# A change to a kernel

A Trainium2 kernel in raw Bass for eight cores. Each change is traced through the code before it is run; then its result is given, and at the end why.

## The inputs

From the reference program:

~~~python
kernel_name = 'mk_macaron_d2_jaxref_r8_b60e42'
~~~

The reference program's inputs, by name, type and shape, before any split over the cores:

~~~text
L0_attn_x: float32 [16, 256, 128]
L0_attn_w_qkv: float32 [6, 128, 384]
L0_attn_w_out: float32 [6, 128, 128]
L0_attn_b_out: float32 [6, 128]
L0_attn_gamma: float32 [6, 128]
L0_attn_beta: float32 [6, 128]
L0_ffn_gate_w: float32 [8, 128]
L0_ffn_w_gate: float32 [8, 64, 128]
L0_ffn_w_up: float32 [8, 64, 128]
L0_ffn_w_down: float32 [8, 128, 64]
L1_attn_W_in: float32 [128, 512]
L1_attn_conv_k: float32 [4, 1, 256]
L1_attn_conv_b: float32 [256]
L1_attn_W_xproj: float32 [256, 48]
L1_attn_W_dt: float32 [16, 256]
L1_attn_b_dt: float32 [256]
L1_attn_A_log: float32 [256, 16]
L1_attn_D: float32 [256]
L1_attn_W_out: float32 [256, 128]
L1_ffn_wqkv: float32 [2, 128, 1536]
L1_ffn_q_scale: float32 [2, 64]
L1_ffn_k_scale: float32 [2, 64]
L1_ffn_wo: float32 [2, 512, 128]
L1_ffn_ln_g: float32 [2, 128]
L1_ffn_ln_b: float32 [2, 128]
L1_ffn_w1: float32 [2, 128, 682]
L1_ffn_b1: float32 [2, 682]
L1_ffn_w2: float32 [2, 341, 128]
L1_ffn_b2: float32 [2, 128]
~~~

## The kernel

This version passes the check below. Parts that the changes do not touch are left out, as marked.

~~~python
from contextlib import ExitStack
import numpy as np
import concourse.bass as bass
from concourse import mybir
FP32 = mybir.dt.float32
BF16 = mybir.dt.bfloat16
ALU = mybir.AluOpType
ACT = mybir.ActivationFunctionType
AX = mybir.AxisListType
P = 128
CORES = 8
BATCH, SEQ_LEN, DIM = 16, 256, 128
SEQS = BATCH // CORES
# ... lines 14 to 32 left out
    def sem(self, name):
        kind = name.split("_")[0]
        if kind not in self.sems:
            self.sems[kind], self.sem_stacks[kind] = {}, self.stack.enter_context(ExitStack())
        if name not in self.sems[kind]:
            self.sems[kind][name] = self.sem_stacks[kind].enter_context(self.nc.semaphore(name))
        return self.sems[kind][name]
# ... lines 40 to 64 left out
        at = 0
# ... lines 66 to 74 left out
def place(k):
    nc = k.nc
    k.psum = k.stack.enter_context(nc.psum_tensor("psum", [P, 8, 512], FP32))
# ... lines 78 to 85 left out
    k.rot_cos = k.sbuf("rot_cos", [P, layers * (SEQ_LEN // P), 2, HEAD_DIM])
    k.rot_sin = k.sbuf("rot_sin", [P, layers * (SEQ_LEN // P), 2, HEAD_DIM])
# ... lines 88 to 90 left out
    k.ident, k.loc_wa, k.loc_wf = k.const["ident"], k.const["loc_wa"], k.const["loc_wf"]
# ... lines 92 to 108 left out
def prepare_tables(k, pool, piece, pieces):
# ... lines 110 to 112 left out
    if piece < layers:
        for tab, const, by in ((k.rot_cos, "loc_cos", "loc_scale"), (k.rot_sin, "loc_sin", "loc_scale_swapped")):
            nc.gpsimd.tensor_tensor(tab[:, T * piece:T * (piece + 1)], k.const[const],
                                    k.const[by][:, piece:piece + 1].broadcast_to([P, T, 2, HEAD_DIM]), ALU.mult)
    if piece == 1:
        nc.gpsimd.tensor_copy(k.loc_mask[:], k.const["loc_mask"])
        nc.gpsimd.tensor_copy(k.loc_ident[:], k.ident)
        pool.wait_ge(k.pack_loaded["ssm"], 16)
    if piece >= layers:
        size = 2 * SSM_STATE // (pieces - layers)
        rows = slice((piece - layers) * size, (piece - layers + 1) * size)
        nc.gpsimd.tensor_copy(k.ssm_pick[:, rows, :], k.const["ssm_pick"][:, rows].unsqueeze(2).broadcast_to([P, size, P]))
def keep_warm(k, pe, out, times):
    for _ in range(times):
        k.nc.tensor.matmul(out[:, 0:P], k.ident[:], k.ident[:], start=True, stop=True)
# ... lines 128 to 143 left out
        last = k.nc.vector.bn_stats(b.stats[:, j, :], tile(j))
# ... lines 145 to 148 left out
        last = k.nc.vector.bn_aggr(b.mv[:, j, :], b.stats[:, j, :])
# ... lines 150 to 155 left out
def norm_apply(k, dve, b, t, out, tile, done):
    dve.wait_ge(b.rstd_ready, t + 1)
    for j in range(b.tiles):
        last = k.nc.vector.tensor_scalar(out(j), tile(j), b.mv[:, j, 0:1], b.rstd[:, j:j + 1],
                                         ALU.subtract, ALU.mult)
    last.then_inc(*done)
def moe_stage(k, name, opening=False, follow=None):
    nc, psum, x = k.nc, k.psum, k.x
# ... lines 164 to 167 left out
    W = GT * P
    C = MOE_CHUNKS
    with ExitStack() as mem:
        def sb(n, shape, dtype=FP32):
            return k.sbuf(f"{name}_{n}", shape, dtype, mem)
# ... lines 173 to 181 left out
        first = sb("first", [P, 2, GT])
# ... lines 183 to 190 left out
        hid = sb("hid", [P, 2, W])
# ... lines 192 to 210 left out
        def bank(u): return psum[:, 3 + u, 0:W]
        def onehot_bank(u): return psum[0:EXPERTS, 3 + u, W:2 * W]
        def gate_ps(s): return psum[:, 5 + s, 0:W]
        def up_ps(s): return psum[:, 5 + s, W:2 * W]
        MASK = psum[:, 7, 0:W]
        def tiles(ap, t):
            return ap[:, bass.ts(t, GT), :]
        def transpose_h(pe, t, u):
            pe.wait_ge(h_ready, t + 1)
            for j in range(GT):
                last = nc.tensor.transpose(bank(u)[:, j * P:(j + 1) * P], h[:, u, j, :], k.ident[:])
# ... lines 222 to 228 left out
        def transpose_scaled(pe, t, u):
            pe.wait_ge(hs_ready, t + 1)
            for j in range(GT):
                nc.tensor.transpose(bank(u)[:, j * P:(j + 1) * P], hs[:, u, j, :], k.ident[:])
            for j in range(GT):
                last = nc.tensor.transpose(onehot_bank(u)[:, j * P:(j + 1) * P],
                                           onehot[:, u, j, :], k.ident[:])
# ... lines 236 to 246 left out
        def down(pe, t, u, c):
            pe.wait_ge(hid_ready, C * t + c + 1)
            for j in range(GT):
                last = nc.tensor.matmul(bank(u)[:, j * P:(j + 1) * P], hid[:, c % 2, j * P:(j + 1) * P],
# ... lines 251 to 264 left out
        def normalize(dve, t, u):
            dve.wait_ge(rstd_ready, t + 1)
            for j in range(GT):
                last = nc.vector.tensor_scalar(h[:, u, j, :], x[:, bass.ts(GT * t + j, 1), :], mv[:, u, j, 0:1],
                                               rstd[:, u, j:j + 1], ALU.subtract, ALU.mult)
            last.then_inc(h_ready, 1)
        def choose(dve, t, u):
# ... lines 272 to 275 left out
            nc.vector.tensor_tensor(is_top[:, u], logits,
                                    top[:, u, :].unsqueeze(2).broadcast_to([P, GT, EXPERTS]),
                                    ALU.is_equal).then_inc(front[u], 1)
            dve.wait_ge(front[u], 3)
            nc.vector.tensor_tensor(ranked[:, u], is_top[:, u], rank[:], ALU.mult).then_inc(front[u], 1)
# ... lines 281 to 283 left out
            nc.vector.tensor_tensor(onehot[:, u], ranked[:, u],
                                    first[:, u, :].unsqueeze(2).broadcast_to([P, GT, EXPERTS]), ALU.is_equal)
            dve.wait_ge(tanh_ready, t + 1)
            nc.vector.tensor_scalar(rw[:, u, :], tanh[:, u, :], 0.5, 0.5, ALU.mult, ALU.add).then_inc(front[u], 1)
            dve.wait_ge(front[u], 6)
            for j in range(GT):
                last = nc.vector.tensor_scalar(hs[:, u, j, :], h[:, u, j, :], rw[:, u, j:j + 1], None, ALU.mult)
            last.then_inc(hs_ready, 1)
        def hidden(dve, t, u, c):
            s = c % 2
            dve.wait_ge(silu_ready, C * t + c + 1)
            nc.vector.tensor_tensor(su[:, s, :], silu[:, s, :], up_ps(s), ALU.mult).then_inc(su_ready, 1)
            dve.wait_ge(su_ready, C * t + c + 1)
            dve.wait_ge(mask_in_psum, C * t + c + 1)
            nc.vector.tensor_tensor(hid[:, s, :], su[:, s, :], MASK, ALU.mult).then_inc(hid_ready, 1)
        def add_result(dve, t, u):
            dve.wait_ge(out_ready, t + 1)
            nc.vector.scalar_tensor_tensor(tiles(x, t), bank(u).rearrange("p (j f) -> p j f", f=DIM), 0.5,
                                           tiles(x, t), ALU.mult, ALU.add).then_inc(x_done, 1)
        def copy_hT(act, t, u):
            act.wait_ge(hT_in_psum, t + 1)
            nc.scalar.activation(hT[:, u, :], bank(u), ACT.Copy).then_inc(hT_ready, 1)
# ... lines 306 to 308 left out
        def copy_hsT(act, t, u):
            act.wait_ge(hsT_in_psum, t + 1)
            nc.scalar.activation(hsT[:, u, :], bank(u), ACT.Copy)
            nc.scalar.activation(maskT[:, u, :], onehot_bank(u), ACT.Copy).then_inc(hsT_ready, 1)
# ... lines 313 to 409 left out
def linear_attention_stage(k, name="lin"):
    nc, psum, x, y = k.nc, k.psum, k.x, k.y
# ... lines 412 to 414 left out
    with ExitStack() as mem:
        def sb(n, shape):
            return k.sbuf(f"{name}_{n}", shape, FP32, mem)
# ... lines 418 to 430 left out
        def sem(n):
            return k.sem(f"{name}_{n}")
# ... lines 433 to 444 left out
        def part(s, bank, at, n): return psum[:, 4 * s + bank, at:at + n]
# ... lines 446 to 452 left out
        def unit(l, s): return SEQS * l + s
# ... lines 454 to 457 left out
        def transpose_h(pe, l, s):
            pe.wait_ge(h_ready, unit(l, s) + 1)
            for j in range(T):
                last = nc.tensor.transpose(hT_ps(s)[:, tile(j)], h[:, s, j, :], k.ident[:])
# ... lines 462 to 501 left out
        def inverse_q(dve, l, s):
            dve.wait_ge(exp_q_ready, unit(l, s) + 1)
            nc.vector.reciprocal(inv_q[:, s, :], sum_q[:, s, :]).then_inc(inv_q_ready, 1)
        def inverse_k(dve, l, s):
            dve.wait_ge(exp_k_ready, unit(l, s) + 1)
            nc.vector.reciprocal(inv_k[:, s, :], sum_k[:, s, :]).then_inc(inv_k_ready, 1)
        def scale_WO(dve, l, s):
            dve.wait_ge(inv_q_ready, unit(l, s) + 1)
            nc.vector.tensor_scalar(WO[:, s, :], W_out(l), inv_q[:, s, :], None, ALU.mult).then_inc(WO_ready, 1)
        def scale_q(dve, l, s):
            dve.wait_ge(qo_in_psum, unit(l, s) + 1)
            dve.wait_ge(inv_k_ready, unit(l, s) + 1)
            for j in range(T):
                last = nc.vector.tensor_scalar(qo[:, s, j, :], qo_ps(s)[:, tile(j)], inv_k[:, s, j:j + 1], None, ALU.mult)
# ... lines 516 to 535 left out
        def copy_vT(act, l, s):
            act.wait_ge(v_in_psum, unit(l, s) + 1)
            nc.scalar.activation(vT[:, s, :], v_ps(s), ACT.Copy).then_inc(vT_ready, 1)
        def copy_G(act, l, s):
            act.wait_ge(G_in_psum, unit(l, s) + 1)
            nc.scalar.activation(G[:, s, :], G_ps(s), ACT.Copy).then_inc(G_ready, 1)
        def add_bias(pool, l, s):
            settle(pool, h_ready, unit(l, s) + 1)
            rows = y[:, rows_of(s), :]
            nc.gpsimd.tensor_tensor(rows, rows, bias[:, l:l + 1, :].broadcast_to([P, T, DIM]), ALU.add).then_inc(bias_added, 1)
# ... lines 546 to 624 left out
def state_space(k, name, mem):
    nc, psum, x = k.nc, k.psum, k.x
    GT = SEQ_LEN // P
    GROUPS = TILES // GT
    W = GT * P
    GS = W // SEQ_LEN
    C = SSM_INNER // P
# ... lines 632 to 639 left out
    def sb(n, shape, dtype=FP32):
        return k.sbuf(f"{name}_{n}", shape, dtype, mem)
# ... lines 642 to 690 left out
    FA, FB = psum[:, 0, 0:W], psum[:, 1, 0:W]
    def b_bank(n): return psum[:, 4 + n % 2, 0:W]
    C_BANK = psum[:, 6, 0:W]
    DRIVE_BANK = psum[:, 2, 0:C * W].rearrange("p (c w) -> p c w", c=C)
    WARM_BANK = psum[:, 3, :]
# ... lines 696 to 698 left out
    def y_bank(c): return psum[:, 7, c * W:(c + 1) * W]
# ... lines 700 to 702 left out
    def pe_front(pe, n, t, u):
        if n == 3:
            pe.wait_ge(h_ready, t + 1)
            for j in range(GT):
                last = nc.tensor.transpose(FB[:, j * P:(j + 1) * P], h[:, j, :], k.ident[:])
# ... lines 708 to 744 left out
    def accumulate(pe, t, n, before):
# ... lines 746 to 748 left out
        for c in range(C):
            last = nc.tensor.matmul(y_bank(c), k.ident[:], read[:, n % DEPTH, c, :],
# ... lines 751 to 781 left out
    def dve_front(dve, n, t, u):
# ... lines 783 to 788 left out
        if 5 <= n < 5 + SSM_TAPS:
# ... lines 790 to 792 left out
            for c in range(C):
                src = padded[:, c, :, tap:tap + SEQ_LEN]
                if tap == 0:
                    nc.vector.tensor_scalar(conv[:, c], src, taps[:, c, 0:1], conv_b[:, c:c + 1],
                                            ALU.mult, ALU.add).then_inc(conv_steps, 1)
                else:
                    dve.wait_ge(conv_steps, C * SSM_TAPS * t + C * (tap - 1) + c + 1)
                    nc.vector.scalar_tensor_tensor(conv[:, c], src, taps[:, c, tap:tap + 1], conv[:, c],
                                                   ALU.mult, ALU.add).then_inc(conv_steps, 1)
# ... lines 802 to 811 left out
        if n == 13:
# ... lines 813 to 815 left out
            nc.vector.tensor_tensor(dtu[:, u], dt[:, u], u_act[:, u], ALU.mult).then_inc(dtu_ready, 1)
    def dve_gate(dve, t, u):
        dve.wait_ge(y_added, DEPTH + N * (t + 1))
        for c in range(C):
            last = nc.vector.scalar_tensor_tensor(gated[:, c, :], u_act[:, u, c, :], skip[:, c:c + 1],
                                                  y_bank(c), ALU.mult, ALU.add)
        last.then_inc(y_left, 1)
    def pool_gate(pool, t, u):
        settle(pool, y_left, t + 1)
        nc.gpsimd.tensor_tensor(gated[:], gated[:], z_act[:, u], ALU.mult).then_inc(gated_ready, 1)
# ... lines 826 to 829 left out
    def dve_drive(dve, t, u, n):
# ... lines 831 to 835 left out
        nc.vector.tensor_tensor(drive_of(t, n), dtu[:, u],
                                psum[:, 4 + n % 2:5 + n % 2, 0:W].broadcast_to([P, C, W]), ALU.mult).then_inc(drive_ready, 1)
    def dve_scan(dve, t, n):
# ... lines 839 to 842 left out
        nc.vector.tensor_tensor_scan(state[:, n % DEPTH].rearrange("p c w -> p (c w)"),
                                     decay[:, n % DEPTH].rearrange("p s l -> p (s l)"),
                                     drive_of(t, n).rearrange("p c w -> p (c w)"), 0.0, ALU.mult, ALU.add)\
# ... lines 846 to 863 left out
    def act_front(act, n, t, u):
        if n == 4:
            act.wait_ge(hT_in_psum, t + 1)
            nc.scalar.activation(hT[:], FB, ACT.Copy).then_inc(hT_ready, 1)
        if n == 5:
            act.wait_ge(padding_zero, 1)
            act.wait_ge(xin_in_psum, t + 1)
            for c, bank in enumerate((FA, FB)):
                last = nc.scalar.activation(padded[:, c, :, PAD:PAD + SEQ_LEN],
                                            bank.rearrange("p (q l) -> p q l", l=SEQ_LEN), ACT.Copy)
# ... lines 874 to 880 left out
        if n == 10:
            act.wait_ge(xdbl_in_psum, t + 1)
            nc.scalar.activation(dt_low[:], FA[0:SSM_RANK, :], ACT.Copy)
            nc.scalar.activation(bc[0:64, u, :], FA[0:64, :], ACT.Copy).then_inc(low_ready, 1)
# ... lines 885 to 903 left out
    def act_work(act, t, u, nxt, prev, follow):
        for n in range(N):
            act.wait_ge(c_in_psum, N * t + n + 1)
            act.wait_ge(read_ready, N * t + n + 1)
            nc.scalar.activation(c_row[:, n % DEPTH, :], C_BANK, ACT.Copy).then_inc(c_ready, 1)
# ... lines 909 to 918 left out
    def pool_work(pool, t, u, nxt, prev, follow):
        for n in range(N):
# ... lines 921 to 924 left out
            nc.gpsimd.tensor_tensor(read[:, s], state[:, s],
                                    c_row[:, s:s + 1, :].broadcast_to([P, C, W]), ALU.mult).then_inc(read_ready, 1)
# ... lines 927 to 934 left out
    def prepare_dve(dve):
        nc.vector.memset(padded[:], 0.0).then_inc(padding_zero, 1)
        dve.wait_ge(A_exp_ready, 1)
        nc.vector.tensor_scalar(A[:], A[:], -1.0, None, ALU.mult).then_inc(A_ready, 1)
# ... lines 939 to 941 left out
    def main(follow):
        nonlocal decay, drive, state, c_row, read, gated
        with ExitStack() as work:
            def sb(n, shape):
                return k.sbuf(f"{name}_{n}", shape, FP32, work)
# ... lines 947 to 999 left out
HEADS, HEAD_DIM, WINDOW = 8, 64, 64
INNER = HEADS * HEAD_DIM
# ... lines 1002 to 1004 left out
def local_attention(k, name, mem):
    nc, psum, x, y = k.nc, k.psum, k.x, k.y
    T = SEQ_LEN // P
    LAYERS = k.shapes["loc_wa"][1]
    HP = HEADS // 2
    HALF = HP // 2
    STEPS = 4
    QK = 2 * INNER
    C = HID_CHUNKS
# ... lines 1014 to 1021 left out
    def sb(n, shape, dtype=FP32):
        return k.sbuf(f"{name}_{n}", shape, dtype, mem)
# ... lines 1024 to 1033 left out
    outer = [NormBuffers(k, f"{name}_outer{s}", f"loc_outer{s}", T, mem) for s in range(SEQS)]
    def sem(n):
        return k.sem(f"loc_{n}")
    edge_zero, x_done = sem("edge_zero"), sem("x_done")
    y_for_attn, y_for_ffn = sem("y_for_attn"), sem("y_for_ffn")
    hT_in_psum, hT_ready = sem("hT_in_psum"), sem("hT_ready")
    v_in_psum, v_ready = sem("v_in_psum"), sem("v_ready")
    def q_and_k(what):
        return sem(f"q_{what}"), sem(f"k_{what}")
    qk_in_psum, square_ready, by_sin_ready = q_and_k("in_psum"), q_and_k("square_ready"), q_and_k("by_sin_ready")
    ss_ready, inv_norm_ready = q_and_k("ss_ready"), q_and_k("inv_norm_ready")
    sum_ready, rot_ready = q_and_k("sum_ready"), q_and_k("rot_ready")
# ... lines 1046 to 1052 stand in the diff
    fhT_in_psum, fhT_ready = sem("fhT_in_psum"), sem("fhT_ready")
    up_done, gelu_ready, hid_ready = sem("up_done"), sem("gelu_ready"), sem("hid_ready")
    ffn_in_psum, bias_added = sem("ffn_in_psum"), sem("bias_added")
    HT = psum[:, 3, 0:SEQ_LEN]
    def qk_bank(j, b): return psum[:, 2 * j + b, :]
    def v_bank(j): return psum[:, j, :]
# ... lines 1059 to 1064 stand in the diff
    def a_ps(s, c): return f_half(s, (2, 3, 1)[c], 0)
    def g_ps(s, c): return f_half(s, (2, 3, 1)[c], 1)
    def unit(l, s): return SEQS * l + s
    def rows_of(s): return slice(T * s, T * (s + 1))
    def after(eng, sem, value):
        if value > 0:
            eng.wait_ge(sem, value)
    def transpose_rows(pe, l, s):
        pe.wait_ge(y_for_attn, unit(l, s) + 1)
        for b in range(2):
            after(pe, qkT_ready[b], T * unit(l, s))
        for j in range(T):
            last = nc.tensor.transpose(HT[:, j * P:(j + 1) * P], y[:, T * s + j, :], k.ident[:])
        last.then_inc(hT_in_psum, 1)
# ... lines 1079 to 1086 left out
    def transpose_qk(pe, l, s, j, b):
# ... lines 1088 to 1093 left out
        for c in range(HP):
            last = nc.tensor.transpose(qkT_bank(j, b)[:, c * P:(c + 1) * P],
                                       qk[:, j, b * INNER + c * P:b * INNER + (c + 1) * P], k.ident[:])
        last.then_inc(qkT_in_psum[b], 1)
    def scores(pe, l, s, half):
        n = unit(l, s)
        if half == 0:
# ... lines 1101 to 1104 left out
            after(pe, oT_ready, 2 * n - 1)
            after(pe, y_for_ffn, n)
        else:
            after(pe, oT_ready, 2 * n)
            after(pe, prob_T_ready, STEPS * n)
        for e in range(2):
            nc.tensor.matmul(score_bank(2 * half + e), ident_bf[:], mask[:], start=True, stop=False, skip_group_check=True)
        W = WINDOW
        blocks = ((slice(0, P), slice(0, P), 0, slice(0, P)),
                  (slice(0, P), slice(P, P + W), 1, slice(P, P + W)),
                  (slice(0, W), slice(P + W, 2 * P), 1, slice(W, P)),
                  (slice(W, P), slice(P + W, 2 * P), 1, slice(P + W, 2 * P)))
        for c in range(HALF):
            for rows, cols, j, keys in blocks:
                for e in range(2):
                    d = slice(HEAD_DIM * e, HEAD_DIM * (e + 1))
                    last = nc.tensor.matmul(score_bank(2 * half + e)[rows, 2 * c * P + cols.start:2 * c * P + cols.stop],
                                            qT[d, s, HALF * half + c, j * P + rows.start:j * P + rows.stop],
                                            kT[d, s, HALF * half + c, keys],
# ... lines 1124 to 1130 stand in the diff
    def weighted(pe, l, s, half):
        n = unit(l, s)
        pe.wait_ge(v_ready, T * (n + 1))
        pe.wait_ge(prob_T_ready, STEPS * n + 2 * half + 2)
        for c in range(HALF):
            for cols, values in ((slice(0, P), v[:, s, 0]), (slice(P, P + WINDOW), v_mid[:, s]),
                                 (slice(P + WINDOW, 2 * P), v[:, s, 1])):
                for e in range(2):
                    head = 2 * (HALF * half + c) + e
                    last = nc.tensor.matmul(
                        o_bank(half)[HEAD_DIM * e:HEAD_DIM * (e + 1), c * SEQ_LEN + cols.start:c * SEQ_LEN + cols.stop],
# ... lines 1142 to 1147 stand in the diff
            for c in range(HP):
                last = nc.tensor.matmul(ATTN[:, j * P:(j + 1) * P], oT[:, c, j * P:(j + 1) * P], w_o(l)[:, c, :],
                                        start=(c == 0), stop=(c == HP - 1))
        last.then_inc(attn_in_psum, 1)
    def shift_rows(pe, l, s):
        pe.wait_ge(y_for_ffn, unit(l, s) + 1)
        if s == 0:
            for b in range(2):
                pe.wait_ge(qkT_ready[b], T * (unit(l, 1) + 1))
        nc.tensor.matmul(shifted_ps(s), shift[:], y[:, rows_of(s), DIM // 2:DIM], start=True, stop=False,
                         skip_group_check=True)
        nc.tensor.matmul(shifted_ps(s)[:, 1:T, :], carry[:], y[:, T * s:T * (s + 1) - 1, DIM // 2:DIM],
                         start=False, stop=True, skip_group_check=True).then_inc(shifted_in_psum, 1)
    def transpose_normed(pe, l, s):
        pe.wait_ge(fh_ready, unit(l, s) + 1)
        for j in range(T):
            last = nc.tensor.transpose(f_half(s, 1, 0)[:, j * P:(j + 1) * P], fh[:, s, j, :], k.ident[:])
        last.then_inc(fhT_in_psum, 1)
    def up(pe, l, s, c):
        pe.wait_ge(fhT_ready, unit(l, s) + 1)
        nc.tensor.matmul(g_ps(s, c), w_1(l)[:, C + c, :], fhT[:, s, :], start=True, stop=True)
        nc.tensor.matmul(a_ps(s, c), w_1(l)[:, c, :], fhT[:, s, :], start=True, stop=True).then_inc(up_done, 1)
    def down(pe, l, s, c):
        pe.wait_ge(hid_ready, C * unit(l, s) + c + 1)
        for j in range(T):
            last = nc.tensor.matmul(f_half(s, 0, 1)[:, j * P:(j + 1) * P], hid[:, s, c, j * P:(j + 1) * P],
# ... lines 1174 to 1177 left out
    def by_head(ap):
        return ap.rearrange("p (h d) -> p h d", d=HEAD_DIM)
    def table(tab, l, j, b, cols):
        return tab[:, T * l + j, b:b + 1, cols].broadcast_to([P, HEADS, cols.stop - cols.start])
    def rotate(dve, l, s, j, b):
        i = T * unit(l, s) + j
        H = HEAD_DIM // 2
        lo, hi = slice(0, H), slice(H, HEAD_DIM)
# ... lines 1186 to 1188 left out
        nc.vector.tensor_tensor(by_head(qk[:, j, b * INNER:(b + 1) * INNER]), raw,
                                table(rot_cos, l, j, b, slice(0, HEAD_DIM)), ALU.mult)
        nc.vector.tensor_tensor(out[:, :, lo], raw[:, :, hi], table(rot_sin, l, j, b, lo), ALU.mult)
        nc.vector.tensor_tensor(out[:, :, hi], raw[:, :, lo], table(rot_sin, l, j, b, hi), ALU.mult)\
# ... lines 1193 to 1199 left out
          .then_inc(ss_ready[b], 1)
    def unit_norm(dve, l, s, j, b):
        i = T * unit(l, s) + j
        dve.wait_ge(sum_ready[b], i + 1)
        dve.wait_ge(inv_norm_ready[b], i + 1)
        half = by_head(qk[:, j])[:, of(b)]
        nc.vector.scalar_tensor_tensor(half, inv_norm[:, s, j, of(b)].unsqueeze(2).broadcast_to([P, HEADS, HEAD_DIM]),
                                       INV_NORM_MAX, half, ALU.min, ALU.mult).then_inc(rot_ready[b], 1)
    def by_row(ap):
        return ap.rearrange("p (g c) -> p g c", c=P)
    def row_tops(dve, l, s, a):
# ... lines 1211 to 1224 stand in the diff
        nc.vector.tensor_tensor(rows, ATTN.rearrange("p (j f) -> p j f", f=DIM), rows, ALU.add).then_inc(y_for_ffn, 1)
    def ffn_statistics(dve, l, s):
        n = unit(l, s)
        dve.wait_ge(shifted_in_psum, n + 1)
        for j in range(T):
            nc.vector.bn_stats(f_stats[:, s, j, 0:6], y[:, T * s + j, 0:DIM // 2])
            last = nc.vector.bn_stats(f_stats[:, s, j, 6:12], shifted_ps(s)[:, j, :])
        last.then_inc(f_stats_done, 1)
        settle(dve, f_stats_done, n + 1)
        for j in range(T):
            last = nc.vector.bn_aggr(f_mv[:, s, j, :], f_stats[:, s, j, :])
        last.then_inc(f_mean_done, 1)
        dve.wait_ge(f_mean_done, n + 1)
        nc.vector.tensor_scalar(f_var[:, s, :], f_mv[:, s, :, 1], EPS, None, ALU.add).then_inc(f_var_ready, 1)
    def ffn_normalize(dve, l, s):
        dve.wait_ge(f_rstd_ready, unit(l, s) + 1)
        for j in range(T):
            for h, src in ((0, y[:, T * s + j, 0:DIM // 2]), (1, shifted_ps(s)[:, j, :])):
                last = nc.vector.tensor_scalar(fh[:, s, j, h * DIM // 2:(h + 1) * DIM // 2], src, f_mv[:, s, j, 0:1],
                                               f_rstd[:, s, j:j + 1], ALU.subtract, ALU.mult)
        last.then_inc(fh_ready, 1)
    def ffn_affine(dve, l, s):
        dve.wait_ge(fhT_in_psum, unit(l, s) + 1)
        nc.vector.tensor_scalar(fhT[:, s, :], f_half(s, 1, 0), ln_g[:, l:l + 1], ln_b[:, l:l + 1],
                                ALU.mult, ALU.add).then_inc(fhT_ready, 1)
    def hidden(dve, l, s, c):
        dve.wait_ge(gelu_ready, C * unit(l, s) + c + 1)
        nc.vector.scalar_tensor_tensor(hid[:, s, c, :], a_ps(s, c), b1[:, 2 * C * l + c:2 * C * l + c + 1],
                                       gelu[:, s, c, :], ALU.add, ALU.mult).then_inc(hid_ready, 1)
# ... lines 1254 to 1259 left out
    def shifted_copy(dst, src, done):
        H = DIM // 2
        nc.scalar.activation(dst[0:H, :], src[0:H, :], ACT.Copy).then_inc(done, 1)
        nc.scalar.activation(dst[H:DIM, 1:SEQ_LEN], src[H:DIM, 0:SEQ_LEN - 1], ACT.Copy).then_inc(done, 1)
# ... lines 1264 to 1270 left out
    def copy_v(act, l, s, j):
        act.wait_ge(v_in_psum, T * unit(l, s) + j + 1)
        half = slice(WINDOW, P) if j == 0 else slice(0, WINDOW)
        nc.scalar.activation(v_mid[half, s, :], v_bank(j)[half, :], ACT.Copy)
        nc.scalar.activation(v[:, s, j, :], v_bank(j), ACT.Copy).then_inc(v_ready, 1)
    def copy_qkT(act, l, s, j, b):
        act.wait_ge(qkT_in_psum[b], T * unit(l, s) + j + 1)
        nc.scalar.activation((qT, kT)[b][:, s, :, j * P:(j + 1) * P],
                             qkT_bank(j, b).rearrange("p (c n) -> p c n", n=P), ACT.Copy).then_inc(qkT_ready[b], 1)
    def exponential(act, l, s, a):
        act.wait_ge(top_ready, STEPS * unit(l, s) + a + 1)
        for g in range(STEPS):
            cols = slice(g * P, (g + 1) * P)
            last = nc.scalar.activation(prob[:, a, cols], score_bank(a)[:, cols], ACT.Exp,
                                        bias=neg_top[:, a, g:g + 1], accum_out=total[:, a, g:g + 1])
        last.then_inc(exp_ready, 1)
# ... lines 1287 to 1297 stand in the diff
        nc.scalar.activation(gelu[:, s, c, :], g_ps(s, c), ACT.Gelu, bias=b1[:, i:i + 1]).then_inc(gelu_ready, 1)
    def add_sin(pool, l, s, j, b):
        i = T * unit(l, s) + j
        settle(pool, by_sin_ready[b], i + 1)
        half = slice(b * INNER, (b + 1) * INNER)
        nc.gpsimd.tensor_tensor(qk[:, j, half], qk[:, j, half], by_sin[:, j, half], ALU.add)\
          .then_inc(sum_ready[b], 1)
    def inverse_norms(pool, l, s, j, b):
        pool.wait_ge(ss_ready[b], T * unit(l, s) + j + 1)
        nc.gpsimd.tensor_tensor(inv_norm[:, s, j, of(b)], ss[:, s, j, of(b)], k.neg_half[:, 0:HEADS], ALU.pow)\
          .then_inc(inv_norm_ready[b], 1)
    def ffn_rstd(pool, l, s):
        pool.wait_ge(f_var_ready, unit(l, s) + 1)
        nc.gpsimd.tensor_tensor(f_rstd[:, s, :], f_var[:, s, :], k.neg_half[:, 0:T], ALU.pow).then_inc(f_rstd_ready, 1)
    def add_bias(pool, l, s):
        settle(pool, fh_ready, unit(l, s) + 1)
        rows = y[:, rows_of(s), :]
        nc.gpsimd.tensor_tensor(rows, rows, b2[:, l:l + 1, :].broadcast_to([P, T, DIM]), ALU.add).then_inc(bias_added, 1)
# ... lines 1316 to 1321 left out
    def finish(dve, s):
        dve.wait_ge(y_for_attn, SEQS * LAYERS + s + 1)
        nc.vector.scalar_tensor_tensor(x[:, rows_of(s), :], y[:, rows_of(s), :], 0.5, x[:, rows_of(s), :],
                                       ALU.mult, ALU.add).then_inc(x_done, 1)
# ... lines 1326 to 1369 left out
            for j in range(T):
                copy_qkT(act, 0, 0, j, (QUERIES, KEYS)[n - 16])
    def begin_pool(pool, n):
        if n == 6:
            norm_rstd(k, pool, outer[0], 0)
        if n in (11, 12):
            add_sin(pool, 0, 0, n - 11, KEYS)
            inverse_norms(pool, 0, 0, n - 11, QUERIES)
        if n in (13, 14):
            add_sin(pool, 0, 0, n - 13, QUERIES)
        if n == 15:
            for j in range(T):
                inverse_norms(pool, 0, 0, j, KEYS)
    def run(follow):
        nonlocal neg_top, total, inv_total, prob, prob_T, oT, f_stats, f_mv, f_var, f_rstd, fh, fhT, gelu, hid
        with ExitStack() as work:
            def sb(n, shape):
                return k.sbuf(f"{name}{1 if follow else 2}_{n}", shape, FP32, work)
            neg_top = sb("neg_top", [P, STEPS, STEPS])
            total = sb("total", [P, STEPS, STEPS])
            inv_total = sb("inv_total", [P, STEPS, STEPS])
            prob = sb("prob", [P, STEPS, 512])
            prob_T = sb("prob_T", [P, STEPS, 512])
            oT = sb("oT", [P, HP, SEQ_LEN])
            f_stats = sb("f_stats", [P, SEQS, T, 2 * 6])
            f_mv = sb("f_mv", [P, SEQS, T, 2])
            f_var = sb("f_var", [P, SEQS, T])
            f_rstd = sb("f_rstd", [P, SEQS, T])
            fh = sb("fh", [P, SEQS, T, DIM])
            fhT = sb("fhT", [P, SEQS, SEQ_LEN])
            gelu = sb("gelu", [P, SEQS, C, SEQ_LEN])
            hid = sb("hid", [P, SEQS, C, SEQ_LEN])
            with nc.Block() as block:
                @block.tensor
                def _(pe):
                    for l in range(LAYERS):
                        more = l + 1 < LAYERS
                        scores(pe, l, 0, 0)
                        transpose_rows(pe, l, 1)
                        project(pe, l, 1, 0, KEYS)
                        scores(pe, l, 0, 1)
                        project(pe, l, 1, 0, QUERIES)
                        project(pe, l, 1, 1, QUERIES)
                        transpose_prob(pe, l, 0, 0)
                        transpose_prob(pe, l, 0, 1)
# ... lines 1415 to 1424 stand in the diff
                        attention_out(pe, l, 0)
                        transpose_qk(pe, l, 1, 1, QUERIES)
                        shift_rows(pe, l, 0)
                        scores(pe, l, 1, 0)
                        scores(pe, l, 1, 1)
                        transpose_normed(pe, l, 0)
                        transpose_prob(pe, l, 1, 0)
                        up(pe, l, 0, 0)
                        up(pe, l, 0, 1)
                        up(pe, l, 0, 2)
                        transpose_prob(pe, l, 1, 1)
                        transpose_prob(pe, l, 1, 2)
                        transpose_prob(pe, l, 1, 3)
# ... lines 1438 to 1448 stand in the diff
                        if not more and follow:
                            follow.pe(pe, 4)
                        attention_out(pe, l, 1)
                        if more:
                            project(pe, l + 1, 0, 0, QUERIES)
                        if not more:
                            keep_warm(k, pe, psum[:, 3, :], WARM["tail_out"])
                        shift_rows(pe, l, 1)
                        if not more and follow:
                            follow.pe(pe, 6)
                        if more:
                            project(pe, l + 1, 0, 1, QUERIES)
                            project(pe, l + 1, 0, 1, KEYS)
                        if not more:
                            keep_warm(k, pe, psum[:, 3, :], WARM["tail_normed"])
                        transpose_normed(pe, l, 1)
                        if more:
                            project_v(pe, l + 1, 0, 1)
                            keep_warm(k, pe, psum[:, 7, :], WARM["loc_normed1"])
# ... lines 1468 to 1471 left out
                        if not more:
                            keep_warm(k, pe, psum[:, 3, :], WARM["tail_up"])
# ... lines 1474 to 1484 left out
                            transpose_qk(pe, l + 1, 0, 0, QUERIES)
                            transpose_qk(pe, l + 1, 0, 1, QUERIES)
                        down(pe, l, 1, 2)
                @block.vector
                def _(dve):
                    outer_statistics(dve, 1)
                    outer_apply(dve, 1)
                    if follow:
                        follow.prepare_dve(dve)
                    for l in range(LAYERS):
                        more = l + 1 < LAYERS
# ... lines 1496 to 1534 stand in the diff
                            finish(dve, 0)
                        if not more and follow:
                            follow.dve(dve, 2)
                            follow.dve(dve, 3)
                            follow.dve(dve, 5)
                            follow.dve(dve, 6)
                            follow.dve(dve, 7)
                            follow.dve(dve, 8)
                        add_attention(dve, l, 1)
                        if more:
                            head_squares(dve, l + 1, 0, 0, KEYS)
# ... lines 1546 to 1574 left out
                def _(act):
                    if follow:
                        follow.prepare_act(act)
                    for l in range(LAYERS):
                        more = l + 1 < LAYERS
                        copy_hT(act, l, 1)
                        exponential(act, l, 0, 0)
                        exponential(act, l, 0, 1)
                        square_qk(act, l, 1, 0, KEYS)
                        exponential(act, l, 0, 2)
                        square_qk(act, l, 1, 0, QUERIES)
                        copy_prob_T(act, l, 0, 0)
                        exponential(act, l, 0, 3)
                        copy_prob_T(act, l, 0, 1)
                        copy_prob_T(act, l, 0, 2)
# ... lines 1590 to 1600 stand in the diff
                        exponential(act, l, 1, 0)
                        exponential(act, l, 1, 1)
                        exponential(act, l, 1, 2)
                        exponential(act, l, 1, 3)
                        copy_prob_T(act, l, 1, 0)
                        gate(act, l, 0, 0)
                        gate(act, l, 0, 1)
                        gate(act, l, 0, 2)
# ... lines 1609 to 1620 stand in the diff
                            square_qk(act, l + 1, 0, 1, QUERIES)
                        if not more and follow:
                            follow.act(act, 5)
                        if more:
                            square_qk(act, l + 1, 0, 1, KEYS)
                            copy_v(act, l + 1, 0, 1)
                        if not more and follow:
                            follow.act(act, 9)
                        gate(act, l, 1, 0)
                        if more:
                            copy_v(act, l + 1, 0, 0)
                            copy_qkT(act, l + 1, 0, 0, KEYS)
# ... lines 1633 to 1644 left out
                def _(pool):
                    norm_rstd(k, pool, outer[1], 0)
                    for l in range(LAYERS):
# ... lines 1648 to 1658 left out
                        if more:
                            add_sin(pool, l + 1, 0, 0, KEYS)
                            inverse_norms(pool, l + 1, 0, 0, KEYS)
                        if not more and follow:
                            follow.pool(pool, 2)
                        ffn_rstd(pool, l, 1)
                        if more:
                            inverse_norms(pool, l + 1, 0, 0, QUERIES)
                            inverse_norms(pool, l + 1, 0, 1, QUERIES)
                            add_sin(pool, l + 1, 0, 1, KEYS)
                        add_bias(pool, l, 1)
                        if more:
                            add_sin(pool, l + 1, 0, 0, QUERIES)
                            inverse_norms(pool, l + 1, 0, 1, KEYS)
                            add_sin(pool, l + 1, 0, 1, QUERIES)
    neg_top = total = inv_total = prob = prob_T = oT = f_stats = f_mv = f_var = f_rstd = fh = fhT = gelu = hid = None
    return Steps(run, begin_pe, begin_dve, begin_act, begin_pool)
def store_stage(k):
    nc = k.nc
    with nc.Block() as block:
        @block.sync
        def _(sp):
            sp.dma_start(k.dram["out"], k.x[:]).then_inc(k.stored, 16)
            sp.wait_ge(k.stored, 16)
def build(nc, dram, shapes):
    with ExitStack() as stack:
        k = Core(nc, dram, shapes, stack)
        place(k)
        local = local_attention(k, "loc", stack)
        with ExitStack() as opening:
            load_stage(k, opening)
# ... lines 1690 to 1700 left out
def shape_constants():
    c = {"ident": np.eye(P, dtype=np.float32)}
    expert_of = 2 * np.arange(MOE_CHUNKS)[:, None] + np.arange(P)[None, :] // EXPERT_HID
    c["moe_sel"] = (np.arange(EXPERTS)[:, None, None] == expert_of[None]).astype(np.float32)
    c["moe_rank"] = np.broadcast_to(EXPERTS - np.arange(EXPERTS, dtype=np.float32), (P, 2, EXPERTS))
# ... lines 1706 to 1709 left out
    half = np.arange(0, HEAD_DIM, 2, dtype=f)
    inv_freq = f(1.0) / f(10000.0) ** (half / f(HEAD_DIM))
    pos = np.arange(SEQ_LEN, dtype=f)
    angle = pos[:, None] * inv_freq[None, :]
    base = (half + f(0.4 * HEAD_DIM)) / f(1.4 * HEAD_DIM)
    stretch = base[None, :] ** ((pos - SEQ_LEN // 2) / f(WINDOW // 2))[:, None]
    both = np.stack([8 * stretch, 1 / stretch], axis=1)
    cos, sin = np.cos(angle)[:, None] * both, np.sin(angle)[:, None] * both
    def by_tile(v):
        return v.reshape(SEQ_LEN // P, P, 2, HEAD_DIM).swapaxes(0, 1).astype(f)
# ... lines 1720 to 1722 left out
    own, before, never = j <= i, j >= i, np.zeros((WINDOW, WINDOW), bool)
# ... lines 1724 to 1730 left out
def layouts(i):
# ... lines 1732 to 1740 left out
    a["lin_bias"] = np.broadcast_to(i["L0_attn_b_out"], (P,) + i["L0_attn_b_out"].shape)
# ... lines 1742 to 1758 left out
    hid = i["L1_ffn_w2"].shape[1]
    def pad(v, axis):
        width = [(0, 0)] * v.ndim
        width[axis] = (0, HID_CHUNKS * P - hid)
# ... lines 1763 to 1765 left out
    a["loc_wf"] = np.concatenate([pad(w1[..., :hid], 2), pad(w1[..., hid:], 2), w2], axis=2).swapaxes(0, 1)
    b1 = np.stack([pad(b1[:, :hid], 1), pad(b1[:, hid:], 1)], axis=1)
    a["loc_b1"] = b1.reshape(layers * 2 * HID_CHUNKS, P).T
    a["loc_b2"] = np.broadcast_to(i["L1_ffn_b2"], (P,) + i["L1_ffn_b2"].shape)
# ... lines 1770 to 1772 left out
    a["loc_scale"] = np.broadcast_to(scale, (P,) + scale.shape)
    a["loc_scale_swapped"] = np.broadcast_to(np.roll(scale, HEAD_DIM // 2, axis=-1), (P,) + scale.shape)
    return a
PACKS = {
    "first": ("ident", "moe_gate", "moe_rank", "moe_sel"),
# ... lines 1778 to 1808 left out
~~~

## The check

Each version is built for the chip and then run in the instruction-level simulator with its race detector on. The run must end, and the outputs must be finite and agree with the reference within bounds. A version can fail by a data race, a semaphore race, a deadlock, NaN or inf, wrong values, a read of memory that it has not written, or a refusal by the build. The simulator fills memory that was never written with NaN and refuses most reads of bytes that still belong to an earlier tile.

## Change 1, to the kernel above

~~~diff
--- before.py
+++ after.py
@@ -1046,7 +1046,7 @@
     qkT_in_psum, qkT_ready = q_and_k("T_in_psum"), q_and_k("T_ready")
     scores_in_psum, top_ready = sem("scores_in_psum"), sem("top_ready")
     exp_ready, inv_total_ready = sem("exp_ready"), sem("inv_total_ready")
-    prob_ready, prob_T_in_psum, prob_T_ready = sem("prob_ready"), sem("prob_T_in_psum"), sem("prob_T_ready")
+    prob_T_in_psum, prob_T_ready = sem("prob_T_in_psum"), sem("prob_T_ready")
     oT_in_psum, oT_ready, attn_in_psum = sem("oT_in_psum"), sem("oT_ready"), sem("attn_in_psum")
     shifted_in_psum, f_stats_done, f_mean_done = sem("shifted_in_psum"), sem("f_stats_done"), sem("f_mean_done")
     f_var_ready, f_rstd_ready, fh_ready = sem("f_var_ready"), sem("f_rstd_ready"), sem("fh_ready")
@@ -1059,6 +1059,7 @@
     def qkT_bank(j, b): return psum[:, (2 + b, b)[j], :]
     def score_bank(a): return psum[:, 4 + a, :]
     def o_bank(half): return psum[:, 4 + 2 * half, :]
+    def total_bank(half): return psum[:, 5 + 2 * half, :]
     ATTN = psum[:, 5, 0:SEQ_LEN]
     def f_half(s, bank, half): return psum[:, 4 * s + bank, half * SEQ_LEN:(half + 1) * SEQ_LEN]
     def shifted_ps(s): return f_half(s, 0, 0)[:, 0:T * DIM // 2].rearrange("p (j f) -> p j f", j=T)
@@ -1124,7 +1125,7 @@
                                             start=False, stop=True, skip_group_check=True)
         last.then_inc(scores_in_psum, 1)
     def transpose_prob(pe, l, s, a):
-        pe.wait_ge(prob_ready, STEPS * unit(l, s) + a + 1)
+        pe.wait_ge(exp_ready, STEPS * unit(l, s) + a + 1)
         for g in range(4):
             last = nc.tensor.transpose(score_bank(a)[:, g * P:(g + 1) * P], prob[:, a, g * P:(g + 1) * P], k.ident[:])
         last.then_inc(prob_T_in_psum, 1)
@@ -1142,6 +1143,14 @@
                         values[:, HEAD_DIM * head:HEAD_DIM * (head + 1)],
                         prob_T[:, 2 * half + e, 2 * c * P + cols.start:2 * c * P + cols.stop], start=True, stop=True)
         last.then_inc(oT_in_psum, 1)
+    def spread_totals(pe, l, s, half):
+        n = unit(l, s)
+        pe.wait_ge(inv_total_ready, 2 * n + half + 1)
+        pe.wait_ge(prob_T_ready, STEPS * n + 2 * half + 2)
+        for g in range(STEPS):
+            for e in range(2):
+                nc.tensor.transpose(total_bank(half)[HEAD_DIM * e:HEAD_DIM * (e + 1), g * P:(g + 1) * P],
+                                    inv_total[:, 2 * half + e, g:g + 1].broadcast_to([P, HEAD_DIM]), k.ident[:])
     def attention_out(pe, l, s):
         pe.wait_ge(oT_ready, 2 * unit(l, s) + 2)
         for j in range(T):
@@ -1211,14 +1220,16 @@
         dve.wait_ge(scores_in_psum, 2 * unit(l, s) + a // 2 + 1)
         nc.vector.tensor_reduce(neg_top[:, a, :], by_row(score_bank(a)), AX.X, ALU.max, negate=True)\
           .then_inc(top_ready, 1)
-    def divide(dve, l, s, a):
-        i = STEPS * unit(l, s) + a
-        dve.wait_ge(exp_ready, i + 1)
-        nc.vector.reciprocal(inv_total[:, a, :], total[:, a, :]).then_inc(inv_total_ready, 1)
-        dve.wait_ge(inv_total_ready, i + 1)
-        nc.vector.tensor_tensor(by_row(prob[:, a]), by_row(prob[:, a]),
-                                inv_total[:, a, :].unsqueeze(2).broadcast_to([P, STEPS, P]),
-                                ALU.mult).then_inc(prob_ready, 1)
+    def invert_totals(dve, l, s, half):
+        dve.wait_ge(exp_ready, STEPS * unit(l, s) + 2 * half + 2)
+        nc.vector.reciprocal(inv_total[:, 2 * half:2 * half + 2, :], total[:, 2 * half:2 * half + 2, :])\
+          .then_inc(inv_total_ready, 1)
+    def divide(dve, l, s, half):
+        dve.wait_ge(oT_in_psum, 2 * unit(l, s) + half + 1)
+        after(dve, attn_in_psum, unit(l, s))
+        nc.vector.tensor_tensor(oT[:, HALF * half:HALF * (half + 1), :],
+                                o_bank(half).rearrange("p (c n) -> p c n", n=SEQ_LEN),
+                                total_bank(half).rearrange("p (c n) -> p c n", n=SEQ_LEN), ALU.mult).then_inc(oT_ready, 1)
     def add_attention(dve, l, s):
         dve.wait_ge(attn_in_psum, unit(l, s) + 1)
         rows = y[:, rows_of(s), :]
@@ -1287,11 +1298,6 @@
     def copy_prob_T(act, l, s, a):
         act.wait_ge(prob_T_in_psum, STEPS * unit(l, s) + a + 1)
         nc.scalar.activation(prob_T[:, a, :], score_bank(a), ACT.Copy).then_inc(prob_T_ready, 1)
-    def copy_oT(act, l, s, half):
-        act.wait_ge(oT_in_psum, 2 * unit(l, s) + half + 1)
-        after(act, attn_in_psum, unit(l, s))
-        nc.scalar.activation(oT[:, HALF * half:HALF * (half + 1), :],
-                             o_bank(half).rearrange("p (c n) -> p c n", n=SEQ_LEN), ACT.Copy).then_inc(oT_ready, 1)
     def gate(act, l, s, c):
         act.wait_ge(up_done, C * unit(l, s) + c + 1)
         i = 2 * C * l + C + c
@@ -1415,10 +1421,12 @@
                         project(pe, l, 1, 1, KEYS)
                         transpose_prob(pe, l, 0, 2)
                         project_v(pe, l, 1, 0)
+                        transpose_prob(pe, l, 0, 3)
+                        spread_totals(pe, l, 0, 0)
                         weighted(pe, l, 0, 0)
                         project_v(pe, l, 1, 1)
-                        transpose_prob(pe, l, 0, 3)
                         transpose_qk(pe, l, 1, 0, KEYS)
+                        spread_totals(pe, l, 0, 1)
                         weighted(pe, l, 0, 1)
                         transpose_qk(pe, l, 1, 1, KEYS)
                         transpose_qk(pe, l, 1, 0, QUERIES)
@@ -1438,11 +1446,13 @@
                         down(pe, l, 0, 0)
                         down(pe, l, 0, 1)
                         down(pe, l, 0, 2)
+                        spread_totals(pe, l, 1, 0)
                         weighted(pe, l, 1, 0)
                         if not more and follow:
                             follow.pe(pe, 3)
                         if more:
                             transpose_rows(pe, l + 1, 0)
+                        spread_totals(pe, l, 1, 1)
                         weighted(pe, l, 1, 1)
                         if more:
                             project(pe, l + 1, 0, 0, KEYS)
@@ -1496,39 +1506,39 @@
                         row_tops(dve, l, 0, 0)
                         row_tops(dve, l, 0, 1)
                         rotate(dve, l, 1, 0, KEYS)
-                        divide(dve, l, 0, 0)
                         row_tops(dve, l, 0, 2)
-                        divide(dve, l, 0, 1)
                         row_tops(dve, l, 0, 3)
                         head_squares(dve, l, 1, 0, KEYS)
-                        divide(dve, l, 0, 2)
                         rotate(dve, l, 1, 0, QUERIES)
+                        invert_totals(dve, l, 0, 0)
                         unit_norm(dve, l, 1, 0, KEYS)
                         rotate(dve, l, 1, 1, KEYS)
+                        invert_totals(dve, l, 0, 1)
                         head_squares(dve, l, 1, 0, QUERIES)
                         head_squares(dve, l, 1, 1, QUERIES)
+                        divide(dve, l, 0, 0)
                         head_squares(dve, l, 1, 1, KEYS)
-                        divide(dve, l, 0, 3)
                         rotate(dve, l, 1, 1, QUERIES)
+                        divide(dve, l, 0, 1)
                         unit_norm(dve, l, 1, 0, QUERIES)
                         unit_norm(dve, l, 1, 1, KEYS)
+                        add_attention(dve, l, 0)
                         unit_norm(dve, l, 1, 1, QUERIES)
-                        add_attention(dve, l, 0)
                         ffn_statistics(dve, l, 0)
                         row_tops(dve, l, 1, 0)
                         ffn_normalize(dve, l, 0)
                         row_tops(dve, l, 1, 1)
                         row_tops(dve, l, 1, 2)
-                        divide(dve, l, 1, 0)
                         row_tops(dve, l, 1, 3)
                         ffn_affine(dve, l, 0)
-                        divide(dve, l, 1, 1)
-                        divide(dve, l, 1, 2)
-                        divide(dve, l, 1, 3)
+                        invert_totals(dve, l, 1, 0)
                         hidden(dve, l, 0, 0)
                         hidden(dve, l, 0, 1)
                         hidden(dve, l, 0, 2)
+                        invert_totals(dve, l, 1, 1)
+                        divide(dve, l, 1, 0)
                         add_ffn(dve, l, 0)
+                        divide(dve, l, 1, 1)
                         if more:
                             rotate(dve, l + 1, 0, 0, KEYS)
                         if not more:
@@ -1590,11 +1600,9 @@
                         square_qk(act, l, 1, 1, QUERIES)
                         copy_v(act, l, 1, 0)
                         square_qk(act, l, 1, 1, KEYS)
-                        copy_oT(act, l, 0, 0)
                         copy_v(act, l, 1, 1)
                         copy_prob_T(act, l, 0, 3)
                         copy_qkT(act, l, 1, 0, KEYS)
-                        copy_oT(act, l, 0, 1)
                         copy_qkT(act, l, 1, 0, QUERIES)
                         copy_qkT(act, l, 1, 1, KEYS)
                         copy_qkT(act, l, 1, 1, QUERIES)
@@ -1609,12 +1617,10 @@
                         copy_prob_T(act, l, 1, 1)
                         copy_prob_T(act, l, 1, 3)
                         copy_prob_T(act, l, 1, 2)
-                        copy_oT(act, l, 1, 0)
                         if more:
                             copy_hT(act, l + 1, 0)
                         if not more and follow:
                             follow.act(act, 4)
-                        copy_oT(act, l, 1, 1)
                         if more:
                             square_qk(act, l + 1, 0, 0, KEYS)
                             square_qk(act, l + 1, 0, 0, QUERIES)
~~~

### Trace

1. The hunks, in order.
 - Semaphores: `prob_ready` goes.
 - Banks: `total_bank(half)` is added, PSUM banks 5 and 7.
 - `transpose_prob` waits on `exp_ready` instead of `prob_ready`.
 - `spread_totals` is new: eight PE transposes from `inv_total` into `total_bank(half)`.
 - `divide` per score bank is replaced by `invert_totals` (reciprocal over two `a`) and a `divide` per half, which writes `oT` and increments `oT_ready`.
 - `copy_oT` on ACT goes.
 - PE order: `transpose_prob(…3)` moves up, and `spread_totals` stands before each `weighted`.
 - DVE order: new placements, with `add_attention(dve, l, 0)` one place earlier.
 - ACT order: the `copy_oT` calls go.

2. `transpose_prob` reads `prob[:, a]`, which `exponential` writes on ACT before `.then_inc(exp_ready, 1)`. ACT issues a = 0, 1, 2, 3, so the target 4n + a + 1 means exactly bank a. For n = 0 the targets are 1 to 4; for n = 1 they are 5 to 8. The transpose overwrites `score_bank(a)`, whose last reader is that same exponential, itself after `top_ready` from the DVE reduction. The order holds.

3. `inv_total_ready` now rises once per half. `invert_totals` waits for 4n + 2·half + 2, so half 0 of unit 0 waits for 2 and half 1 for 4, and both `total` slices are written. `spread_totals` waits for 2n + half + 1: 1, 2, then 3, 4 for unit 1. The DVE list calls half 0 before half 1 in both units. The counts agree.

4. Can `total` or `inv_total` be overwritten early? `exponential(act, l, 1, a)` waits for `top_ready` from `row_tops(dve, l, 1, a)`, queued after `invert_totals(dve, l, 0, 1)` on the strict FIFO VectorE. That row_tops also needs `scores(pe, l, 1, …)`, issued after both spreads of unit 0. The next reciprocal waits for the exponentials of that new unit, so the PE reads of `inv_total` come first.

5. Does `spread_totals` collide in bank 5 or 7? For half 0 it needs `prob_T_ready` ≥ 4n + 2; ACT copies 0 and 1 first, so the copy out of bank 5 is done. For half 1 it needs 4n + 4, all four copies, so the swapped order 3, 2 in unit 1 does no harm. Bank 5 is also `ATTN`: `attention_out` waits for `oT_ready` ≥ 2n + 2, which follows both divides. The next scores wait for `after(pe, oT_ready, 2 * n - 1)` and `after(pe, y_for_ffn, n)`, then for 2n, covering banks 4/5 and 6/7. No conflict shows.

6. The transpose operand: input [128, 64] fp32 with step 0 in the free dim, output 64 partitions starting at 0 or 64, 128 columns at g·128. Four g fill one 2 KiB bank. TensorE may read SBUF and write PSUM, and the start partitions are multiples of 32. Each transpose overwrites, and the two e halves lie in separate quadrants, so nothing accumulates across them.

7. Does the layout match `oT`? Scores put g = 2c + j in columns, with queries on partitions. `weighted` puts head 2·(HALF·half + c) + e at partitions 64e and columns 256c + query. `total_bank` puts 1/total of bank 2·half + e, block g, at partitions 64e and columns 128g + query. Since 128·(2c + j) = 256c + 128j, the two coincide. Deferring the per-query factor past the product with v is exact algebra.

8. Ordering into `divide`: it waits for `oT_in_psum` ≥ 2n + half + 1. That increment sits on the last matmul of `weighted`, behind the spread transposes, and PE matmuls complete in program order per the TensorE page of the Trainium skill. So the unsignalled transposes have landed. `after(dve, attn_in_psum, unit(l, s))` keeps the old `oT` until it has been read.

9. Is there a cycle in unit 0? PE reaches `weighted(0, 0)` needing two prob_T copies and the first reciprocal. DVE reaches `invert_totals(0, 0)` after rotations of unit 1 whose projections PE issued earlier. ACT's `copy_v(act, l, 1, 1)` needs `project_v(pe, l, 1, 1)`, which follows `weighted(0, 0)` and does not need `copy_prob_T` 3. `spread_totals(0, 1)` needs copy 3, queued right after that copy_v. PE's `transpose_qk(pe, l, 1, 0, KEYS)` needs KEYS work that DVE queues before `divide(0, 0)` or at the rotation of (1, 1, KEYS), also earlier. Its exact waits are left out. No cycle is seen.

10. Unit 1: DVE does `hidden` ×3, then `invert_totals(1, 1)`, `divide(1, 0)`, `add_ffn`, `divide(1, 1)`. PE does `down` ×3, spread and weighted for half 0, then `transpose_rows(pe, l + 1, 0)`, which needs `y_for_attn`. The feed-forward result is queued before `divide(1, 1)`, so this closes too. The `follow.pe(pe, 3)` body is left out.

11. The operands of the new `divide` are:
 `nc.vector.tensor_tensor(oT[...], o_bank(half)..., total_bank(half)..., ALU.mult)`.
 `o_bank(half)` is `psum[:, 4 + 2 * half, :]` and `total_bank(half)` is `psum[:, 5 + 2 * half, :]`. Both tensor inputs are in PSUM. The PSUM page of the Trainium skill states that a VectorE instruction may take at most one tensor input from PSUM, and that on the chip the second reads as zeros without an error. Neither input is a pointer scalar, and multiply is not one of the exempt match pairs.

12. Could this be a form used elsewhere in the kernel? The printed VectorE two-input operations pair PSUM with SBUF: `silu` with `up_ps`, then `su` with `MASK` as a separate step, `u_act` with `y_bank`, and `ATTN` with `rows`. None takes two PSUM tensors. The illegal operand is therefore new, and it appears in all four `divide` calls of every layer.

13. Weighing: synchronisation, banks and layout close. The double PSUM input is certain on every schedule. If a rule check meets it, the instruction is refused while the kernel is built, before anything runs. If nothing refuses it and the chip's behaviour is modelled, `oT` is zero and the values are wrong. A pass would need both to be ignored. The refusal comes first in time, so it is the forecast, with wrong values as the runner-up.

Verdict before the run: the build refuses it (chance of passing: 9 in 100).

### Result

The version was refused by the build.

~~~text
AssertionError: tensor_tensor: in0 and in1 cannot both be in PSUM; an instruction reads at most one non-scalar input from PSUM (copy one to SBUF first)
  line 1702, in build: local.run(follow=ssm)
  line 1498, in run: @block.vector
  line 1519, in _: divide(dve, l, 0, 0)
  line 1230, in divide: nc.vector.tensor_tensor(oT[:, HALF * half:HALF * (half + 1), :],
~~~

## Trying a fix

Step 11 found this: `in0` is `o_bank(half)` and `in1` is `total_bank(half)`, refused at line 1230, first from line 1519. One must reach SBUF first; `oT` can hold it. Separately, `divide(dve, l, 1, 1)` now precedes `follow.dve`, while `weighted(pe, l, 1, 1)` follows `follow.pe(pe, 3)`.

~~~diff
--- before.py
+++ after.py
@@ -1048,4 +1048,5 @@
     exp_ready, inv_total_ready = sem("exp_ready"), sem("inv_total_ready")
     prob_T_in_psum, prob_T_ready = sem("prob_T_in_psum"), sem("prob_T_ready")
+    total_copied = sem("total_copied")
     oT_in_psum, oT_ready, attn_in_psum = sem("oT_in_psum"), sem("oT_ready"), sem("attn_in_psum")
     shifted_in_psum, f_stats_done, f_mean_done = sem("shifted_in_psum"), sem("f_stats_done"), sem("f_mean_done")
@@ -1228,7 +1229,9 @@
         dve.wait_ge(oT_in_psum, 2 * unit(l, s) + half + 1)
         after(dve, attn_in_psum, unit(l, s))
-        nc.vector.tensor_tensor(oT[:, HALF * half:HALF * (half + 1), :],
-                                o_bank(half).rearrange("p (c n) -> p c n", n=SEQ_LEN),
-                                total_bank(half).rearrange("p (c n) -> p c n", n=SEQ_LEN), ALU.mult).then_inc(oT_ready, 1)
+        out = oT[:, HALF * half:HALF * (half + 1), :]
+        nc.vector.tensor_copy(out, total_bank(half).rearrange("p (c n) -> p c n", n=SEQ_LEN)).then_inc(total_copied, 1)
+        dve.wait_ge(total_copied, 2 * unit(l, s) + half + 1)
+        nc.vector.tensor_tensor(out, o_bank(half).rearrange("p (c n) -> p c n", n=SEQ_LEN), out,
+                                ALU.mult).then_inc(oT_ready, 1)
     def add_attention(dve, l, s):
         dve.wait_ge(attn_in_psum, unit(l, s) + 1)
@@ -1449,10 +1452,10 @@
                         spread_totals(pe, l, 1, 0)
                         weighted(pe, l, 1, 0)
+                        spread_totals(pe, l, 1, 1)
+                        weighted(pe, l, 1, 1)
                         if not more and follow:
                             follow.pe(pe, 3)
                         if more:
                             transpose_rows(pe, l + 1, 0)
-                        spread_totals(pe, l, 1, 1)
-                        weighted(pe, l, 1, 1)
                         if more:
                             project(pe, l + 1, 0, 0, KEYS)
~~~

Each multiply now reads one PSUM tensor; `total_copied` orders the copy before it at 2n + half + 1, and replaces the removed `prob_ready` in the semaphore total. Moving `weighted(pe, l, 1, 1)` breaks a likely cycle: `pe_front` at n = 3 waits for `h_ready`, likely raised by `follow.dve` behind `divide`. The moved calls need only earlier ACT copies and reciprocals. The remaining risk is the broadcast transpose or a left-out wait. Chance of passing: 81 in 100.

The patched version was refused by the build.

~~~text
DOES NOT COMPILE: (Matmult: I-1790)Source Kernel "kernel:"File "kernel.py",line 1153 [INTERNAL_ERROR] [NCC_IBIR151] PSUM partition on transpose matrix multiplication outputs must be 0, got partition 64 instead!
[cut]
~~~

### A second try, on top of the first

The two-PSUM refusal is gone; a fault it hid now shows. The message gives line 1153, the `nc.tensor.transpose` of change 1's `spread_totals`, and names a transpose output at partition 64 where 0 is required; the rest is cut. `HEAD_DIM * e` with e = 1 is that 64. Trace step 6 allowed 0 or 64 for a transpose. The upper rows are needed, since `weighted` places odd heads there. A plain matmul can write them: `weighted` uses 64-partition outputs at 0 and 64. With the broadcast reciprocals as the stationary operand and `k.ident` as the moving one, output row m, column n sums inv[p] times ident[p, n], which is inv[n]. The other printed transposes start at partition 0, so only this call needs mending.

~~~diff
--- before.py
+++ after.py
@@ -1151,6 +1151,7 @@
         for g in range(STEPS):
             for e in range(2):
-                nc.tensor.transpose(total_bank(half)[HEAD_DIM * e:HEAD_DIM * (e + 1), g * P:(g + 1) * P],
-                                    inv_total[:, 2 * half + e, g:g + 1].broadcast_to([P, HEAD_DIM]), k.ident[:])
+                nc.tensor.matmul(total_bank(half)[HEAD_DIM * e:HEAD_DIM * (e + 1), g * P:(g + 1) * P],
+                                 inv_total[:, 2 * half + e, g:g + 1].broadcast_to([P, HEAD_DIM]), k.ident[:],
+                                 start=True, stop=True)
     def attention_out(pe, l, s):
         pe.wait_ge(oT_ready, 2 * unit(l, s) + 2)
~~~

Each matmul is a complete group with its own 128 columns, so `start=True` clears bits but leaves the neighbouring data, as in `weighted`. Every output column sums one reciprocal and zeros, so the values stay the same within the bounds. The order on TensorE is unchanged. The remaining risks are the step-0 stationary operand and a left-out wait that the build has not yet reached in a run. Chance of passing: 84 in 100.

The patched version passed the check.

The run confirms the repairs of both operands that the build refused; on a chip the patched version was not run. The repair adds one VectorE copy and a wait to each `divide`. Moving `weighted(pe, l, 1, 1)` ahead of `follow.pe(pe, 3)` and `transpose_rows(pe, l + 1, 0)` is not proven: the likely cycle rested on the left-out `follow` bodies.

## Why change 1 failed

Two rules decide this version. The PSUM page of the Trainium skill lets a VectorE instruction take at most one tensor input from PSUM, whichever banks are used. Before the change the division multiplied `prob` by `inv_total`, both in SBUF, and `copy_oT` read PSUM alone through ACT.

The second rule comes from the compiler's message, and the first refusal hid it: an fp32 transpose, as here, must write its PSUM output from partition 0. `spread_totals` also asked for the upper half of the partitions, where `weighted` puts the odd heads. The old transposes met the rule, since those printed all start at partition 0, and a plain matmul may write the upper half, as `weighted` does.

On a chip. The build refuses this version, so no program exists and nothing reaches a chip.

The trace in hindsight. The forecast was right. Step 11 decided it, by setting the definitions of `o_bank` and `total_bank` beside the one-input rule. The first claim of step 12 is too wide: `finish`, with `y` and `x`, takes both inputs from SBUF; that none takes two from PSUM holds.

Step 6 is wrong in one point: a start partition that is a multiple of 32 is not enough for an fp32 transpose, whose PSUM output must start at 0. The trace therefore missed a second refusal, which the first one hid. The step-0 operand of step 6 did go through, as the stationary operand of a matmul in the patched version. The layout of step 7 is borne out, since the patched version keeps it and its values agree.

Step 10 says that unit 1 closes while it leaves out the body of `follow.pe(pe, 3)`. In the last layer that call stands before `weighted(pe, l, 1, 1)`, while `follow.dve` stands behind `divide(dve, l, 1, 1)`. That is likely a cycle if the call waits for `h_ready`. The patched version changed this order before any run reached it, so the runs settle neither reading.

To carry over. When a change moves a multiply onto matmul results that are still in PSUM, resolve each tensor input of the VectorE instruction to its memory: at most one may be in PSUM, even if the two are in different banks. Check separately that each fp32 PE transpose writes its PSUM output from partition 0; a plain fp32 matmul with a 64-partition output may start at 64.
